# Attention phase: the duplication of the selected key rows into the upper half of kT moved from the Vector engine to GpSimd

A Trainium2 kernel in raw Bass, reviewed for correctness before it was run.

## The reference

~~~python
import numpy as np
import jax
import jax.numpy as jnp
def _softmax(x, axis=-1):
    return jax.nn.softmax(x, axis=axis)
def _gelu(x):
    return jax.nn.gelu(x, approximate=True)
def _silu(x):
    return jax.nn.silu(x)
def _sigmoid(x):
    return jax.nn.sigmoid(x)
def _layernorm(x, axis=-1, eps=1e-05):
    m = jnp.mean(x, axis=axis, keepdims=True)
    v = jnp.var(x, axis=axis, keepdims=True)
    return (x - m) / jnp.sqrt(v + eps)
def _scatter_add(tgt, idx, src, axis=0):
    return tgt.at[idx].add(src)
def _segment_sum(src, seg, n):
    return jax.ops.segment_sum(src, seg, n)
kernel_name = 'mk_lm_tower_d1_tok_ids2048_r4_06c1e6'
def setup_inputs(seed: int=0):
    np.random.seed(seed)
    _w = jnp.asarray
    def _rec_inputs():
        import jax
        import jax.numpy as jnp
        _rk = jax.random.key(seed)
        x = jax.random.randint(jax.random.fold_in(_rk, 1), (16, 512), 0, 127990, jnp.int32)
        return x
    x = _rec_inputs()
    def _L0_tok_setup():
        import jax, jax.numpy as jnp
        import numpy as np
        VOCAB = 32000
        EMBED = 512
        N_TRAIN = 64
        BATCH, SEQ = (4, 1024)
        key = jax.random.key(seed)
        k1, k2, k3, k4 = jax.random.split(key, 4)
        x = jax.random.randint(k1, (BATCH, SEQ), 0, VOCAB, dtype=jnp.int64 if jax.config.jax_enable_x64 else jnp.int32)
        W = jax.random.normal(k2, (VOCAB, EMBED), dtype=jnp.float32)
        delta_values = jax.random.normal(k3, (N_TRAIN * EMBED,), dtype=jnp.float32)
        token_indices = jnp.sort(jax.random.randint(k4, (N_TRAIN,), 0, VOCAB, dtype=jnp.int32))
        return {'x': x, 'W': W, 'delta_values': delta_values, 'token_indices': token_indices}
    _L0_tok_all = _L0_tok_setup()
    _L0_tok_in = {k: v for k, v in _L0_tok_all.items() if k in ('W', 'delta_values', 'token_indices')}
    del _L0_tok_all
    def _L0_attn_setup():
        import jax, jax.numpy as jnp
        import numpy as np
        import math
        HIDDEN = 512
        NUM_HEADS = 16
        NUM_KV_HEADS = 8
        HEAD_DIM = HIDDEN // NUM_HEADS
        ROPE_THETA = 1000000.0
        SPARSITY_RATIO = 0.5
        VISION_SPARSITY_RATIO = 0.4
        BATCH = 2
        SEQ = 512
        def rotate_half(x):
            h = x.shape[-1] // 2
            return jnp.concatenate([-x[..., h:], x[..., :h]], axis=-1)
        key = jax.random.key(seed)
        ks = jax.random.split(key, 12)
        s = 1.0 / math.sqrt(HIDDEN)
        return {'hidden_states': jax.random.normal(ks[0], (BATCH, SEQ, HIDDEN), jnp.float32), 'Wq': jax.random.normal(ks[1], (HIDDEN, NUM_HEADS * HEAD_DIM), jnp.float32) * s, 'bq': jax.random.normal(ks[2], (NUM_HEADS * HEAD_DIM,), jnp.float32) * 0.01, 'Wk': jax.random.normal(ks[3], (HIDDEN, NUM_KV_HEADS * HEAD_DIM), jnp.float32) * s, 'bk': jax.random.normal(ks[4], (NUM_KV_HEADS * HEAD_DIM,), jnp.float32) * 0.01, 'Wv': jax.random.normal(ks[5], (HIDDEN, NUM_KV_HEADS * HEAD_DIM), jnp.float32) * s, 'bv': jax.random.normal(ks[6], (NUM_KV_HEADS * HEAD_DIM,), jnp.float32) * 0.01, 'Wo': jax.random.normal(ks[7], (NUM_HEADS * HEAD_DIM, HIDDEN), jnp.float32) * s, 'bo': jax.random.normal(ks[8], (HIDDEN,), jnp.float32) * 0.01, 'Wr': jax.random.normal(ks[9], (HIDDEN, NUM_HEADS), jnp.float32) * s, 'br': jax.random.normal(ks[10], (NUM_HEADS,), jnp.float32) * 0.01}
    _L0_attn_all = _L0_attn_setup()
    _L0_attn_in = {k: v for k, v in _L0_attn_all.items() if k in ('Wq', 'bq', 'Wk', 'bk', 'Wv', 'bv', 'Wo', 'bo', 'Wr', 'br')}
    del _L0_attn_all
    def _L0_ffn_setup():
        import jax, jax.numpy as jnp
        import numpy as np
        L, N, E, H, K = (512, 8, 512, 2048, 8)
        key = jax.random.key(seed)
        ks = jax.random.split(key, 6)
        return {'x': jax.random.normal(ks[0], (L, N, E), dtype=jnp.float32), 'proj1': jax.random.normal(ks[1], (H, E), dtype=jnp.float32) * 0.02, 'proj1_bias': jax.random.normal(ks[2], (H,), dtype=jnp.float32) * 0.02, 'proj2': jax.random.normal(ks[3], (E, H), dtype=jnp.float32) * 0.02, 'proj2_bias': jax.random.normal(ks[4], (E,), dtype=jnp.float32) * 0.02, 'gate_w': jax.random.normal(ks[5], (E, K), dtype=jnp.float32)}
    _L0_ffn_all = _L0_ffn_setup()
    _L0_ffn_in = {k: v for k, v in _L0_ffn_all.items() if k in ('proj1', 'proj1_bias', 'proj2', 'proj2_bias', 'gate_w')}
    del _L0_ffn_all
    return {'x': x, 'L0_tok_W': _L0_tok_in['W'], 'L0_tok_delta_values': _L0_tok_in['delta_values'], 'L0_tok_token_indices': _L0_tok_in['token_indices'], 'L0_attn_Wq': _L0_attn_in['Wq'], 'L0_attn_bq': _L0_attn_in['bq'], 'L0_attn_Wk': _L0_attn_in['Wk'], 'L0_attn_bk': _L0_attn_in['bk'], 'L0_attn_Wv': _L0_attn_in['Wv'], 'L0_attn_bv': _L0_attn_in['bv'], 'L0_attn_Wo': _L0_attn_in['Wo'], 'L0_attn_bo': _L0_attn_in['bo'], 'L0_attn_Wr': _L0_attn_in['Wr'], 'L0_attn_br': _L0_attn_in['br'], 'L0_ffn_proj1': _L0_ffn_in['proj1'], 'L0_ffn_proj1_bias': _L0_ffn_in['proj1_bias'], 'L0_ffn_proj2': _L0_ffn_in['proj2'], 'L0_ffn_proj2_bias': _L0_ffn_in['proj2_bias'], 'L0_ffn_gate_w': _L0_ffn_in['gate_w']}
def reference(x, L0_tok_W, L0_tok_delta_values, L0_tok_token_indices, L0_attn_Wq, L0_attn_bq, L0_attn_Wk, L0_attn_bk, L0_attn_Wv, L0_attn_bv, L0_attn_Wo, L0_attn_bo, L0_attn_Wr, L0_attn_br, L0_ffn_proj1, L0_ffn_proj1_bias, L0_ffn_proj2, L0_ffn_proj2_bias, L0_ffn_gate_w):
    import jax
    import jax.numpy as jnp
    def _L0_tok_ref(x, W, delta_values, token_indices):
        import jax, jax.numpy as jnp
        import numpy as np
        VOCAB = 32000
        EMBED = 512
        N_TRAIN = 64
        BATCH, SEQ = (4, 1024)
        delta = delta_values.reshape(EMBED, N_TRAIN).T
        W_eff = W.at[token_indices].add(delta)
        return W_eff[x]
    def _L0_attn_ref(hidden_states, Wq, bq, Wk, bk, Wv, bv, Wo, bo, Wr, br):
        import jax, jax.numpy as jnp
        import numpy as np
        import math
        HIDDEN = 512
        NUM_HEADS = 16
        NUM_KV_HEADS = 8
        HEAD_DIM = HIDDEN // NUM_HEADS
        ROPE_THETA = 1000000.0
        SPARSITY_RATIO = 0.5
        VISION_SPARSITY_RATIO = 0.4
        BATCH = 2
        SEQ = 512
        def rotate_half(x):
            h = x.shape[-1] // 2
            return jnp.concatenate([-x[..., h:], x[..., :h]], axis=-1)
        bsz, q_len, _ = hidden_states.shape
        q = (hidden_states @ Wq + bq).reshape(bsz, q_len, NUM_HEADS, HEAD_DIM).transpose(0, 2, 1, 3)
        k = (hidden_states @ Wk + bk).reshape(bsz, q_len, NUM_KV_HEADS, HEAD_DIM).transpose(0, 2, 1, 3)
        v = (hidden_states @ Wv + bv).reshape(bsz, q_len, NUM_KV_HEADS, HEAD_DIM).transpose(0, 2, 1, 3)
        pos = jnp.arange(q_len, dtype=jnp.float32)
        inv_freq = 1.0 / ROPE_THETA ** (jnp.arange(0, HEAD_DIM, 2, dtype=jnp.float32) / HEAD_DIM)
        freqs = pos[:, None] * inv_freq[None, :]
        emb = jnp.concatenate([freqs, freqs], axis=-1)
        cos = jnp.cos(emb)[None, None, :, :]
        sin = jnp.sin(emb)[None, None, :, :]
        q = q * cos + rotate_half(q) * sin
        k = k * cos + rotate_half(k) * sin
        n_rep = NUM_HEADS // NUM_KV_HEADS
        k = jnp.repeat(k, n_rep, axis=1)
        v = jnp.repeat(v, n_rep, axis=1)
        routing = jax.nn.sigmoid(hidden_states @ Wr + br).transpose(0, 2, 1)
        ratio = VISION_SPARSITY_RATIO if q_len > 128 else SPARSITY_RATIO
        topk = max(1, min(int(q_len * ratio), q_len))
        _, idx = jax.lax.top_k(routing, topk)
        mask = jax.vmap(jax.vmap(lambda i: jnp.zeros((q_len,), bool).at[i].set(True)))(idx)
        scores = jnp.einsum('bhqd,bhkd->bhqk', q, k) / math.sqrt(HEAD_DIM)
        sparse = jnp.where(mask[:, :, None, :], scores, -jnp.inf)
        probs = jax.nn.softmax(sparse.astype(jnp.float32), axis=-1).astype(q.dtype)
        out = jnp.einsum('bhqk,bhkd->bhqd', probs, v)
        out = out.transpose(0, 2, 1, 3).reshape(bsz, q_len, NUM_HEADS * HEAD_DIM)
        return out @ Wo + bo
    def _L0_ffn_ref(x, proj1, proj1_bias, proj2, proj2_bias, gate_w):
        import jax, jax.numpy as jnp
        import numpy as np
        L, N, E, H, K = (512, 8, 512, 2048, 8)
        dst = jnp.argmax(jnp.einsum('lne,ek->lnk', x, gate_w), axis=-1)
        h = jax.nn.gelu(jnp.einsum('lne,he->lnh', x, proj1) + proj1_bias, approximate=False)
        out = jnp.einsum('lnh,eh->lne', h, proj2) + proj2_bias
        del dst
        return out
    h = _L0_tok_ref(x, L0_tok_W, L0_tok_delta_values, L0_tok_token_indices)
    h = h + _L0_attn_ref(_layernorm(h, axis=-1), L0_attn_Wq, L0_attn_bq, L0_attn_Wk, L0_attn_bk, L0_attn_Wv, L0_attn_bv, L0_attn_Wo, L0_attn_bo, L0_attn_Wr, L0_attn_br)
    h = h + _L0_ffn_ref(_layernorm(h, axis=-1), L0_ffn_proj1, L0_ffn_proj1_bias, L0_ffn_proj2, L0_ffn_proj2_bias, L0_ffn_gate_w)
    return h
_drawn_inputs = setup_inputs
def setup_inputs(seed=0):
    import zlib
    import numpy as np
    out = dict(_drawn_inputs(seed))
    spreads = {}
    factors = {'L0_tok_delta_values': 3.21,
     'L0_attn_bq': 32.691,
     'L0_attn_bk': 64.0,
     'L0_attn_bv': 5.715,
     'L0_attn_bo': 6.513,
     'L0_ffn_proj1_bias': 5.832,
     'L0_ffn_proj2_bias': 3.252}
    for name, (base, spread) in spreads.items():
        noise = np.random.default_rng([zlib.crc32(name.encode()), seed]).standard_normal(out[name].shape)
        drawn = base * np.exp(spread * noise) if base else spread * noise
        out[name] = jnp.asarray(drawn.astype(out[name].dtype))
    for name, factor in factors.items():
        out[name] = (out[name] * factor).astype(out[name].dtype)
    return out
~~~

## The kernel before

This version passed the check below.

Parts that the change does not touch are left out, as marked.

~~~python
from contextlib import ExitStack
import numpy as np
import concourse.bass as bass
from concourse import mybir
F32 = mybir.dt.float32
F32R = mybir.dt.float32r
I32 = mybir.dt.int32
ALU = mybir.AluOpType
ACT = mybir.ActivationFunctionType
AX = mybir.AxisListType
P = 128
B, S, D = 16, 512, 512
V = 32000
NTRAIN = 64
T = S // P
C = D // P
NH, NKV, HD = 16, 8, 32
KEEP = int(S * 0.4)
HALF = KEEP // 2
QKV = (NH + 2 * NKV) * HD
ROPE = (NH + NKV) * HD
SCALE = float(HD) ** -0.5
H = 2048
HC = H // P
EPS = 1e-5
GROUP = P // NH
NG = B // GROUP
class Event:
    def __init__(self, ctx, nc, name, per, base=0):
        self.sem, self.per, self.base = ctx.enter_context(nc.semaphore(name)), per, base
    def start(self, eng):
        if self.base:
            eng.sem_inc(self.sem, self.base)
    def wait(self, eng, i, n):
        assert n + self.base >= 1, "a wait that might be against zero"
# ... lines 36 to 45 left out
def embed_phase(nc, keep, a, scr):
    with ExitStack() as ctx:
        sb = lambda name, shape, dt=F32: ctx.enter_context(nc.sbuf_tensor(name, shape, dt))
# ... lines 49 to 74 left out
        ps_delta = [ctx.enter_context(nc.psum_tensor(f"ps_delta{t}", [P, D], F32)) for t in range(T)]
        ps_xT = [ctx.enter_context(nc.psum_tensor(f"ps_xT0{n}", [P, C, P], F32)) for n in range(2)]
        ps_route = ctx.enter_context(nc.psum_tensor("ps_route", [NH, S], F32))
        ps_ids = ctx.enter_context(nc.psum_tensor("ps_ids", [P, B * T], F32))
        passed = ev("passed")
        ids_in = ev("ids_in")
        small_in = ev("small_in")
# ... lines 82 to 116 left out
        with nc.Block() as block:
# ... lines 118 to 161 left out
            def _(pool):
# ... lines 163 to 171 left out
                def front(i, m):
                    h_ready.wait(pool, i, -T)
                    pool.tensor_copy(ids_now[:, m, :], id_col[:, bass.ds(i * T, T)]).then_inc(ids_now_ready.sem, 1)
                    ids_now_ready.wait(pool, i, 1)
                    pool.sem_inc(passed.sem)
                    for t in range(T):
                        pool.indirect_dma_start(out=rows[:, m, t, :], out_offset=None, in_=a["W"],
                                                in_offset=bass.IndirectOffsetOnAxis(ap=ids_now[:, m, t:t + 1], axis=0)
                                                ).then_inc(gathered[m][t].sem, 16)
                def body(i, m, more):
# ... lines 182 to 188 left out
                    product_ready.wait(pool, i, 1)
                    pool.sem_inc(passed.sem)
                    pool.tensor_scalar(shift[:, m], shift[:, m], -1.0, None, ALU.mult).then_inc(shift_ready.sem, 1)
                    pool.tensor_copy(keep["rstd"][:, bass.ds(i * T, T)], rstd[:, m])
# ... lines 193 to 195 left out
            def _(dve):
# ... lines 197 to 224 left out
                def body(i, m, more):
# ... lines 226 to 238 left out
                    stats_ready.wait(dve, i, T)
                    dve.sem_inc(passed.sem)
                    for t in range(T):
                        dve.bn_aggr(mean_var[:, m, t, :], stats[:, t, :]).then_inc(var_ready.sem, 1)
# ... lines 243 to 304 left out
def choose_phase(nc, keep, a):
    with ExitStack() as ctx:
        sb = lambda name, shape, dt=F32: ctx.enter_context(nc.sbuf_tensor(name, shape, dt))
        ev = lambda name, per=1, base=0: Event(ctx, nc, name, per, base)
        ROUNDS = -(-KEEP // 8)
        REST = KEEP - 8 * (ROUNDS - 1)
        TAKEN, BEYOND = -1.0, 2.0
# ... lines 312 to 319 left out
        ps_pos = [ctx.enter_context(nc.psum_tensor(f"ps_pos{g}", [P, T, P], F32)) for g in range(NG)]
# ... lines 321 to 380 left out
def attend_phase(nc, keep, scr):
    with ExitStack() as ctx:
        sb = lambda name, shape, dt=F32: ctx.enter_context(nc.sbuf_tensor(name, shape, dt))
        ps = lambda name: ctx.enter_context(nc.psum_tensor(name, [P, 512], F32))
        ev = lambda name, per=1, base=0: Event(ctx, nc, name, per, base)
        ident, wqkv, wo = keep["ident"], keep["wqkv"], keep["wo"]
        NP = NH // 2
        NQ = NH // 4
# ... lines 389 to 398 left out
        sel = sb("sel", [P, T, 2, KEEP], F32R)
        kT = sb("kT", [P, 2, 2 * KEEP], F32R)
        vT = sb("vT", [P, 2, 2 * KEEP])
        v = [sb(f"v{n}", [HALF, 2, 2, P], F32R) for n in range(4)]
# ... lines 403 to 413 left out
        ps_o, ps_k, ps_q, ps_m = ps("ps_o"), ps("ps_k"), ps("ps_q"), ps("ps_m")
        passed = ev("passed_a")
        v_zeroed = ev("v_zeroed")
        h_in = ev("h_in", 16)
# ... lines 418 to 426 left out
        q_ready = ev("q_ready", T, 2)
        k_turned = ev("k_turned", T)
        kvhi_ready = ev("kvhi_ready", T)
        kvlo_ready = ev("kvlo_ready", T, 2)
        sel_ready = ev("sel_ready", NP * T)
        picked = ev("picked", NP * T, T)
        kTa_ready = ev("kTa_ready", NP, 1)
        kTb_ready = ev("kTb_ready", NP)
        vT_ready = ev("vT_ready", NP, 1)
        vt_ready = ev("vt_ready", NP)
        v_ready = ev("v_ready", NH)
        q4hi_ready = ev("q4hi_ready", NH)
        q4_ready = ev("q4_ready", NH, 2)
        qt_ready = ev("qt_ready", NH, 2)
        qT_ready = ev("qT_ready", NH, 1)
        s_ready = ev("s_ready", 2 * NH)
        max_ready = ev("max_ready", 2 * NH)
        exp_ready = ev("exp_ready", T * NH, 1)
        pt_ready = ev("pt_ready", 2 * NH)
        phi_ready = ev("phi_ready", 2 * NH)
        plo_ready = ev("plo_ready", 2 * NH, 2)
        pv_ready = ev("pv_ready", NH, 4)
        oT_ready = ev("oT_ready", NQ)
        share_ready = ev("share_ready", NQ)
        ot_ready = ev("ot_ready", NQ)
        attn_ready = ev("attn_ready", NQ)
        at_ready = ev("at_ready", NQ)
        ahi_ready = ev("ahi_ready", NQ)
        alo_ready = ev("alo_ready", NQ, 1)
        proj_ready = ev("proj_ready", T)
        h2_ready = ev("h2_ready", T, T)
        h2_stored = ev("h2_stored", 16 * T, 16)
        tile = lambda t: slice(P * t, P * (t + 1))
        part = lambda s: slice(HALF * s, HALF * (s + 1))
        p_turned = lambda b: ps_p[b][0:HALF, :].rearrange("p (s q) -> p s q", s=2)
        kv_bank = [ps_k, ps_k, ps_s[0], ps_k]
        q_bank = [ps_q, ps_q, ps_s[1], ps_q]
        out_bank = [*ps_s, *ps_p]
        misc = {("v", 0): (alo_ready, 0)}
        before = (v_ready, 2)
        for n in range(NH + 4):
            if n % 2 and n + 1 < NH:
                misc["v", (n + 1) // 2] = before
                before = (v_ready, n + 3)
            if n >= 6 and n % 4 == 2:
                misc["back", n // 4 - 1] = before
                before = (alo_ready, n // 4)
            if n >= 5 and n % 4 == 1:
                misc["out", n // 4 - 1] = before
                before = (attn_ready, n // 4)
        def batches(eng, body, front):
            front(0)
            with eng.Fori(0, B - 1) as i:
                body(i, i + 1)
            body(B - 1, None)
        with nc.Block() as block:
            @block.sync
            def _(sp):
                h2_stored.start(sp)
                def front(j):
                    xn_ready.wait(sp, j, 0)
                    sum_ready.wait(sp, j, 0)
                    sp.dma_start(h[:], scr["h"][bass.ds(j, 1)].rearrange("o (t p) d -> p (o t) d", p=P)
                                 ).then_inc(h_in.sem, 16)
                def body(i, j):
                    if j is not None:
                        front(j)
                    for t in range(T):
                        h2_ready.wait(sp, i, t + 1)
                        sp.dma_start(scr["h2"][bass.ds(i, 1), tile(t), :].rearrange("o p d -> p (o d)"),
                                     h2[:, t, :]).then_inc(h2_stored.sem, 16)
                batches(sp, body, front)
                sp.wait_ge(h2_stored.sem, 16 * (B * T + 1))
            @block.gpsimd
            def _(pool):
                sum_ready.start(pool)
                for n in range(4):
                    pool.memset(v[n][:].bitcast(F32), 0.0).then_inc(v_zeroed.sem, 1)
                pool.memset(vT[0:64, :, :], 0.0).then_inc(v_zeroed.sem, 1)
                q4_ready.start(pool)
                def front(j):
                    for t in range(T):
                        bias_ready.wait(pool, j, 2 * (t + 1))
                        q_ready.wait(pool, j, t + 1 - 2)
                        for n, (lo, k) in enumerate(((0, NH), (NH, NKV))):
                            view = lambda m: (m[:, t % 2, HD * lo:HD * (lo + k)]
                                              .rearrange("p (h two d) -> p h two d", two=2, d=HD // 2))
                            for half in range(2):
                                sin = keep["sin"][:, t:t + 1, n, HD // 2 * half:HD // 2 * (half + 1)]
                                last = pool.tensor_tensor(view(turn2)[:, :, half, :], view(x)[:, :, 1 - half, :],
                                                          sin.to_broadcast([P, k, HD // 2]), ALU.mult)
                        last.then_inc(turn2_ready.sem, 1)
                    q_ready.wait(pool, j, T)
                    quads(j, 0)
                    quads(j, 1)
                def quads(i, hd):
                    qt_ready.wait(pool, i, hd + 1 - 2)
                    q4_ready.wait(pool, i, hd + 1 - 2)
                    src = q[:, :, HD * hd:HD * (hd + 1)].unsqueeze(2).to_broadcast([P, T, 2, HD])
                    pool.sem_inc(passed.sem)
                    pool.tensor_copy(q4[:, hd % 2, :, 0:2, :].bitcast(F32R), src).then_inc(q4hi_ready.sem, 1)
                    q4hi_ready.wait(pool, i, hd + 1)
                    pool.tensor_tensor(q4[:, hd % 2, :, 2:4, :], src, q4[:, hd % 2, :, 0:2, :],
                                       ALU.subtract).then_inc(q4_ready.sem, 1)
                def body(i, j):
                    for hd in range(2, NH):
                        quads(i, hd)
                        if hd == 4:
                            h_in.wait(pool, i, 16)
                            h2_stored.wait(pool, i, 0)
                        if 4 <= hd < 4 + T:
                            pool.tensor_tensor(h2[:, hd - 4, :], h[:, hd - 4, :], keep["bo"][:],
                                               ALU.add).then_inc(sum_ready.sem, 1)
                    if j is not None:
                        front(j)
                batches(pool, body, front)
            @block.scalar
            def _(act):
                exp_ready.start(act)
                kTa_ready.start(act)
                qT_ready.start(act)
                def x_hi(j, t):
                    xt_ready.wait(act, j, t + 1)
                    act.activation(xT[0][:, :, tile(t)], ps_k[:].rearrange("p (c s) -> p c s", c=C),
                                   ACT.Copy).then_inc(xhi_ready.sem, 1)
                def kv_hi(j, t):
                    k_turned.wait(act, j, t + 1)
                    src = x[:, t % 2, NH * HD:QKV].rearrange("p (s g d) -> p s g d", s=2, d=HD)
                    act.activation(kv[:, t, :, :, 0, :].rearrange("p g s d -> p s g d"), src,
                                   ACT.Copy).then_inc(kvhi_ready.sem, 1)
                def k_rows(i, g):
                    picked.wait(act, i, T * (g + 1))
                    act.activation(kT[0:64, g % 2, :], ps_k[0:64, 0:2 * KEEP], ACT.Copy).then_inc(kTa_ready.sem, 1)
                def q_rows(i, hd):
                    qt_ready.wait(act, i, hd + 1)
                    act.activation(qT[:, hd % 2, :], ps_q[:], ACT.Copy).then_inc(qT_ready.sem, 1)
                def exps(i, hd):
                    for s in range(2):
                        max_ready.wait(act, i, 2 * hd + s + 1)
                        for t in (2 * s, 2 * s + 1):
                            act.activation(prob[:, hd % 2, t, :], ps_s[s][:, KEEP * (t % 2):KEEP * (t % 2 + 1)],
                                           ACT.Exp, bias=nmax[:, hd % 2, t:t + 1],
                                           accum_out=total[:, hd, t:t + 1]).then_inc(exp_ready.sem, 1)
                def p_hi(i, hd):
                    pv_ready.wait(act, i, hd + 1 - 2)
                    for b in range(2):
                        pt_ready.wait(act, i, 2 * hd + b + 1)
                        act.activation(pT[0][:, hd % 2, :, 256 * b:256 * (b + 1)], p_turned(b),
                                       ACT.Copy).then_inc(phi_ready.sem, 1)
                def out_rows(i, c):
                    pv_ready.wait(act, i, 4 * (c + 1))
                    act.activation(oT[:], ps_o[:], ACT.Copy).then_inc(oT_ready.sem, 1)
                def a_hi(i, c):
                    at_ready.wait(act, i, c + 1)
                    act.activation(aT[0][:, c, :], ps_m[:], ACT.Copy).then_inc(ahi_ready.sem, 1)
                def front(j):
                    for t in range(T):
                        x_hi(j, t)
                    for t in range(T):
                        kv_hi(j, t)
                    opening(j)
                def opening(j):
                    q_rows(j, 0)
                    k_rows(j, 0)
                    q_rows(j, 1)
                    exps(j, 0)
                def body(i, j):
                    for n in range(NH):
                        p_hi(i, n)
                        if n % 2 == 0 and n + 2 < NH:
                            q_rows(i, n + 2)
                        if n + 1 < NH:
                            exps(i, n + 1)
                        if n % 2 and n + 2 < NH:
                            q_rows(i, n + 2)
                        if n % 2 == 0 and n + 2 < NH:
                            k_rows(i, n // 2 + 1)
                        if n >= 4 and n % 4 == 0:
                            out_rows(i, n // 4 - 1)
                        if n >= 6 and n % 4 == 2:
                            a_hi(i, n // 4 - 1)
                        if j is not None and n >= 7 and n % 2:
                            if n < 15:
                                x_hi(j, (n - 7) // 2)
                            else:
                                kv_hi(j, 0)
                    out_rows(i, NQ - 1)
                    if j is not None:
                        kv_hi(j, 1)
                    a_hi(i, NQ - 1)
                    if j is not None:
                        kv_hi(j, 2)
                        kv_hi(j, 3)
                        opening(j)
                batches(act, body, front)
            @block.vector
            def _(dve):
                xn_ready.start(dve)
                xlo_ready.start(dve)
                q_ready.start(dve)
                plo_ready.start(dve)
                kvlo_ready.start(dve)
                alo_ready.start(dve)
                h2_ready.start(dve)
                dve.wait_ge(v_zeroed.sem, 5)
                vT_ready.start(dve)
                def norm(j, t):
                    if t < 2:
                        q_ready.wait(dve, j, 0)
                    xt_ready.wait(dve, j, t + 1 - 2)
                    dve.tensor_scalar(xn[:, t % 2, :], h[:, t, :], keep["mean"][:, bass.ds(j * T + t, 1)],
                                      keep["rstd"][:, bass.ds(j * T + t, 1)], ALU.subtract,
                                      ALU.mult).then_inc(xn_ready.sem, 1)
                def x_lo(j, t):
                    xhi_ready.wait(dve, j, t + 1)
                    dve.tensor_tensor(xT[1][:, :, tile(t)], ps_k[:].rearrange("p (c s) -> p c s", c=C),
                                      xT[0][:, :, tile(t)].bitcast(F32), ALU.subtract).then_inc(xlo_ready.sem, 1)
                def biases(j, t, n):
                    kvlo_ready.wait(dve, j, t + 1 - 2)
                    qkv_ready.wait(dve, j, 2 * t + n + 1)
                    bank = (kv_bank, q_bank)[n][t]
                    lo, k = ((NH, NKV), (0, NH))[n]
                    at = slice(HD * lo, HD * lo + 512)
                    dve.tensor_tensor(x[:, t % 2, at], bank[:], keep["bqkv"][:, at], ALU.add).then_inc(bias_ready.sem, 1)
                    at = slice(HD * lo, HD * (lo + k))
                    bias_ready.wait(dve, j, 2 * t + n + 1)
                    dve.tensor_tensor(turn1[:, t % 2, at].rearrange("p (h d) -> p h d", d=HD),
                                      x[:, t % 2, at].rearrange("p (h d) -> p h d", d=HD),
                                      keep["cos"][:, t:t + 1, 1 - n, :].to_broadcast([P, k, HD]),
                                      ALU.mult).then_inc(turn1_ready.sem, 1)
                def rotated(j, t):
                    turn2_ready.wait(dve, j, t + 1)
                    turn1_ready.wait(dve, j, 2 * (t + 1))
                    q4_ready.wait(dve, j, 0)
                    at = slice(NH * HD, ROPE)
                    dve.tensor_tensor(x[:, t % 2, at], turn1[:, t % 2, at], turn2[:, t % 2, at],
                                      ALU.add).then_inc(k_turned.sem, 1)
                    at = slice(0, NH * HD)
                    dve.tensor_tensor(q[:, t, :], turn1[:, t % 2, at], turn2[:, t % 2, at],
                                      ALU.add).then_inc(q_ready.sem, 1)
                    kvhi_ready.wait(dve, j, t + 1)
                    k_turned.wait(dve, j, t + 1)
                    view = lambda z: kv[:, t, :, :, z, :].rearrange("p g s d -> p s g d")
                    dve.tensor_tensor(view(1), x[:, t % 2, NH * HD:QKV].rearrange("p (s g d) -> p s g d", s=2, d=HD),
                                      view(0).bitcast(F32), ALU.subtract).then_inc(kvlo_ready.sem, 1)
                def select(i, g, tiles):
                    for t in tiles:
                        picked.wait(dve, i, T * g + t + 1 - T)
                        for n in range(2):
                            last = dve.tensor_scalar(sel[:, t, n, :], keep["iota"][:],
                                                     keep["pos"][:, t, bass.ds(i * NH + 2 * g + n, 1)], None,
                                                     ALU.is_equal)
                        last.then_inc(sel_ready.sem, 1)
                def kv_rows(i, g):
                    picked.wait(dve, i, T * (g + 1))
                    dve.tensor_copy(vT[64:128, g % 2, :], ps_k[64:128, 0:2 * KEEP]).then_inc(vT_ready.sem, 1)
                    kTa_ready.wait(dve, i, g + 1)
                    dve.tensor_copy(kT[64:128, g % 2, :], kT[0:64, g % 2, :]).then_inc(kTb_ready.sem, 1)
                def v_cols(i, g):
                    vt_ready.wait(dve, i, g + 1)
                    for hd in (2 * g, 2 * g + 1):
                        n = hd % 4
                        pv_ready.wait(dve, i, hd + 1 - 4)
                        src = ps_m[0:HALF, 256 * (hd % 2):256 * (hd % 2) + 256].rearrange("p (s x) -> p s x", s=2)
                        dve.tensor_copy(v[n][:, :, :, HD * n:HD * (n + 1)],
                                        src[:, :, 64:128].rearrange("p s (l d) -> p s l d", l=2)
                                        ).then_inc(v_ready.sem, 1)
                def maxima(i, hd):
                    for s in range(2):
                        s_ready.wait(dve, i, 2 * hd + s + 1)
                        dve.tensor_reduce(nmax[:, hd % 2, 2 * s:2 * s + 2],
                                          ps_s[s][:, 0:2 * KEEP].rearrange("p (t k) -> p t k", t=2), AX.X,
                                          ALU.max, negate=True).then_inc(max_ready.sem, 1)
                def p_lo(i, hd):
                    for b in range(2):
                        phi_ready.wait(dve, i, 2 * hd + b + 1)
                        at = slice(256 * b, 256 * (b + 1))
                        dve.tensor_tensor(pT[1][:, hd % 2, :, at], p_turned(b), pT[0][:, hd % 2, :, at].bitcast(F32),
                                          ALU.subtract).then_inc(plo_ready.sem, 1)
                def shares(i, c):
                    exp_ready.wait(dve, i, 16 * (c + 1))
                    dve.reciprocal(share[:, 4 * c:4 * c + 4, :], total[:, 4 * c:4 * c + 4, :]).then_inc(share_ready.sem, 1)
                def normalised(i, c):
                    share_ready.wait(dve, i, c + 1)
                    ot_ready.wait(dve, i, c + 1)
                    dve.tensor_tensor(attn[:].rearrange("p t (n d) -> p t n d", n=4),
                                      ps_m[:].rearrange("p (t n d) -> p t n d", t=T, n=4),
                                      share[:, 4 * c:4 * c + 4, :].rearrange("p n t -> p t n").unsqueeze(3)
                                      .to_broadcast([P, T, 4, HD]), ALU.mult).then_inc(attn_ready.sem, 1)
                def a_lo(i, c):
                    ahi_ready.wait(dve, i, c + 1)
                    dve.tensor_tensor(aT[1][:, c, :], ps_m[:], aT[0][:, c, :].bitcast(F32),
                                      ALU.subtract).then_inc(alo_ready.sem, 1)
                def front(j):
                    h_in.wait(dve, j, 16)
                    norm(j, 0)
                    norm(j, 1)
                    x_lo(j, 0)
                    norm(j, 2)
                    x_lo(j, 1)
                    norm(j, 3)
                    x_lo(j, 2)
                    x_lo(j, 3)
                    for t in range(T):
                        biases(j, t, 0)
                        biases(j, t, 1)
                        if t:
                            rotated(j, t - 1)
                    rotated(j, T - 1)
                    select(j, 0, range(T))
                    kv_rows(j, 0)
                    v_cols(j, 0)
                    maxima(j, 0)
                def rows_out(i, t):
                    if t == 0:
                        sum_ready.wait(dve, i, T)
                    proj_ready.wait(dve, i, t + 1)
                    dve.tensor_tensor(h2[:, t, :], out_bank[t][:], h2[:, t, :], ALU.add).then_inc(h2_ready.sem, 1)
                def body(i, j):
                    select(i, 1, range(T))
                    for n in range(NH):
                        if n + 1 < NH:
                            maxima(i, n + 1)
                        p_lo(i, n)
                        if n >= 4 and n % 4 == 0:
                            shares(i, n // 4 - 1)
                        if n % 2 and n + 1 < NH:
                            v_cols(i, (n + 1) // 2)
                        if n % 2 == 0 and n + 2 < NH:
                            kv_rows(i, n // 2 + 1)
                        if n >= 6 and n % 4 == 2:
                            a_lo(i, n // 4 - 1)
                        if n >= 5 and n % 4 == 1:
                            normalised(i, n // 4 - 1)
                        if n + 3 < NH:
                            if n % 2 == 0 and n + 4 < NH:
                                select(i, n // 2 + 2, (0, 1))
                            elif n % 2:
                                select(i, (n + 3) // 2, (2, 3))
                        if j is not None:
                            if 6 <= n <= 12 and n % 2 == 0:
                                if n == 6:
                                    h_in.wait(dve, j, 16)
                                norm(j, (n - 6) // 2)
                            if 7 <= n <= 13 and n % 2:
                                x_lo(j, (n - 7) // 2)
                            if n >= 14:
                                biases(j, n - 14, 0)
                                biases(j, n - 14, 1)
                    shares(i, NQ - 1)
                    if j is not None:
                        rotated(j, 0)
                        biases(j, 2, 0)
                    normalised(i, NQ - 1)
                    if j is not None:
                        biases(j, 2, 1)
                        rotated(j, 1)
                    a_lo(i, NQ - 1)
                    if j is not None:
                        biases(j, 3, 0)
                        biases(j, 3, 1)
                        rotated(j, 2)
                        rotated(j, 3)
                        select(j, 0, range(T))
                    rows_out(i, 0)
                    rows_out(i, 1)
                    if j is not None:
                        kv_rows(j, 0)
                        v_cols(j, 0)
                        maxima(j, 0)
                    rows_out(i, 2)
                    rows_out(i, 3)
                batches(dve, body, front)
            @block.tensor
            def _(pe):
                xt_ready.start(pe)
                picked.start(pe)
                qt_ready.start(pe)
                pv_ready.start(pe)
                def turn_x(j, t):
                    xn_ready.wait(pe, j, t + 1)
                    xlo_ready.wait(pe, j, t)
                    for c in range(C):
                        last = pe.transpose(ps_k[:, tile(c)], xn[:, t % 2, tile(c)], ident[:])
                    last.then_inc(xt_ready.sem, 1)
                def project(j, t, n):
                    xlo_ready.wait(pe, j, t + 1)
                    if t == 2:
                        exp_ready.wait(pe, j, 0)
                    elif t == 0:
                        (kTa_ready, qT_ready)[n].wait(pe, j, 0)
                        xlo_ready.wait(pe, j, T)
                    else:
                        bias_ready.wait(pe, j, 2 * (t // 2) + n + 1)
                    at = (slice(512, 1024), slice(0, 512))[n]
                    for c in range(C):
                        last = product(pe, (kv_bank, q_bank)[n][t][:], [m[:, c, tile(t)] for m in xT],
                                       [m[:, c, at] for m in wqkv], c == 0, c == C - 1)
                    last.then_inc(qkv_ready.sem, 1)
                def pick(i, j, g):
                    if g == 0:
                        kvlo_ready.wait(pe, i, T)
                    elif g >= 5 and j is not None:
                        xlo_ready.wait(pe, j, g - 4)
                    else:
                        kTa_ready.wait(pe, i, g)
                        vT_ready.wait(pe, i, g)
                    for t in range(T):
                        sel_ready.wait(pe, i, T * g + t + 1)
                        pe.matmul(ps_k[:, 0:2 * KEEP], kv[:, t, g, :, :, :].rearrange("p s l d -> p (s l d)"),
                                  sel[:, t, :, :].rearrange("p n k -> p (n k)"), start=(t == 0),
                                  stop=(t == T - 1)).then_inc(picked.sem, 1)
                def turn_v(i, g):
                    e, n = misc["v", g]
                    e.wait(pe, i, n)
                    vT_ready.wait(pe, i, g + 1)
                    for n in range(2):
                        for s in range(2):
                            at = 256 * n + 128 * s
                            last = pe.transpose(ps_m[0:HALF, at:at + P],
                                                vT[:, g % 2, KEEP * n + HALF * s:KEEP * n + HALF * (s + 1)], ident[:])
                    last.then_inc(vt_ready.sem, 1)
                def turn_q(i, hd):
                    if hd:
                        qT_ready.wait(pe, i, hd)
                    else:
                        bias_ready.wait(pe, i, 2 * T)
                    q4_ready.wait(pe, i, hd + 1)
                    for t in range(T):
                        last = pe.transpose(ps_q[:, tile(t)], q4[:, hd % 2, t, :, :].rearrange("p n d -> p (n d)"), ident[:])
                    last.then_inc(qt_ready.sem, 1)
                def scores(i, hd):
                    qT_ready.wait(pe, i, hd + 1)
                    kTa_ready.wait(pe, i, hd // 2 + 1)
                    kTb_ready.wait(pe, i, hd // 2 + 1)
                    for t in range(T):
                        if t % 2 == 0:
                            if hd:
                                exp_ready.wait(pe, i, T * (hd - 1) + t + 2)
                            else:
                                h2_ready.wait(pe, i, t // 2 + 1 - T)
                        mm = pe.matmul(ps_s[t // 2][:, KEEP * (t % 2):KEEP * (t % 2 + 1)], qT[:, hd % 2, tile(t)],
                                       kT[:, hd // 2 % 2, KEEP * (hd % 2):KEEP * (hd % 2 + 1)], start=True, stop=True)
                        if t % 2:
                            mm.then_inc(s_ready.sem, 1)
                def turn_p(i, hd):
                    for b in range(2):
                        exp_ready.wait(pe, i, T * hd + 2 * b + 2)
                        plo_ready.wait(pe, i, 2 * hd + b + 1 - 2)
                        if hd == 0:
                            h2_ready.wait(pe, i, b + 3 - T)
                        for s in range(2):
                            for t in range(2):
                                last = pe.transpose(p_turned(b)[:, s, tile(t)], prob[:, hd % 2, 2 * b + t, part(s)], ident[:])
                        last.then_inc(pt_ready.sem, 1)
                def values(i, hd):
                    n = hd % 4
                    v_ready.wait(pe, i, hd + 1)
                    plo_ready.wait(pe, i, 2 * hd + 2)
                    if n == 0 and hd:
                        oT_ready.wait(pe, i, hd // 4)
                    for s in range(2):
                        last = product(pe, ps_o[:], [v[n][:, s, l, :] for l in range(2)], [m[:, hd % 2, s, :] for m in pT],
# ... lines 890 to 924 left out
                def body(i, j):
                    for n in range(NH):
# ... lines 927 to 941 left out
                        if j is not None:
                            if 7 <= n <= 13 and n % 2:
                                kTa_ready.wait(pe, i, (n + 1) // 2 + 1)
                                vT_ready.wait(pe, i, (n + 1) // 2 + 1)
                                turn_x(j, (n - 7) // 2)
# ... lines 947 to 970 left out
def ffn_phase(nc, ident, a, scr, out):
    with ExitStack() as ctx:
        sb = lambda name, shape, dt=F32: ctx.enter_context(nc.sbuf_tensor(name, shape, dt))
        ps = lambda name: ctx.enter_context(nc.psum_tensor(name, [P, 512], F32))
        ev = lambda name, per=1, base=0: Event(ctx, nc, name, per, base)
        RING, LAG = 4, 3
# ... lines 977 to 994 left out
        PIECES, EARLY = 16, 4
# ... lines 996 to 1001 left out
        set_ready = ev("set_ready")
        passed = ev("passed_f")
        h_in = ev("h_in_f", 16)
        stats_ready = ev("stats_ready_f", T)
# ... lines 1006 to 1039 left out
        with nc.Block() as block:
# ... lines 1041 to 1111 left out
            def _(dve):
# ... lines 1113 to 1121 left out
                def moments(i):
# ... lines 1123 to 1125 left out
                    stats_ready.wait(dve, i, T)
                    dve.sem_inc(passed.sem)
                    for t in range(T):
                        dve.bn_aggr(mean_var[:, t, :], stats[:, t, :]).then_inc(var_ready.sem, 1)
# ... lines 1130 to 1216 left out
def program(nc, a, out, stop=9):
    scr_of = lambda name, shape: nc.dram_tensor(name, shape, F32, kind="Internal").ap()
# ... lines 1219 to 1221 left out
    with ExitStack() as ctx:
        sb = lambda name, shape, dt=F32: ctx.enter_context(nc.sbuf_tensor(name, shape, dt))
# ... lines 1224 to 1230 left out
        with nc.sbuf_tensor("logits", [P, NG, S], F32) as keep["logit"]:
# ... lines 1232 to 1235 left out
    if stop > 3:
        with ExitStack() as ctx:
            ident = ctx.enter_context(nc.sbuf_tensor("ident_f", [P, P], F32))
# ... lines 1239 to 1264 left out
def kernel(**inputs):
# ... lines 1266 to 1269 left out
    a = {name[3:]: nc.dram_tensor(name, list(array.shape), mybir.dt.from_np(array.dtype), kind="ExternalInput").ap()
         for name, array in arrays.items()}
    out = nc.dram_tensor("out", [B, S, D], F32, kind="ExternalOutput").ap()
# ... lines 1273 to 1275 left out
~~~

## The change

Scores need the 64 selected key rows twice, in partitions 0-63 and 64-127 of `kT`. The Vector engine made the second copy in `kv_rows`, waiting there for ScalarE's copy of the first half. The change gives that copy to GpSimd as `k_again`, once per key-value group, after the two `quads` of the same group. The Vector engine keeps only the value rows (`v_rows`) and no longer stalls on `kTa_ready`.

~~~diff
--- before.py
+++ after.py
@@ -518,8 +518,13 @@
                         last.then_inc(turn2_ready.sem, 1)
                     q_ready.wait(pool, j, T)
                     quads(j, 0)
                     quads(j, 1)
+                    k_again(j, 0)
+                def k_again(i, g):
+                    kTa_ready.wait(pool, i, g + 1)
+                    pool.sem_inc(passed.sem)
+                    pool.tensor_copy(kT[64:128, g % 2, :], kT[0:64, g % 2, :]).then_inc(kTb_ready.sem, 1)
                 def quads(i, hd):
                     qt_ready.wait(pool, i, hd + 1 - 2)
                     q4_ready.wait(pool, i, hd + 1 - 2)
                     src = q[:, :, HD * hd:HD * (hd + 1)].unsqueeze(2).to_broadcast([P, T, 2, HD])
@@ -530,8 +535,10 @@
                                        ALU.subtract).then_inc(q4_ready.sem, 1)
                 def body(i, j):
                     for hd in range(2, NH):
                         quads(i, hd)
+                        if hd % 2:
+                            k_again(i, hd // 2)
                         if hd == 4:
                             h_in.wait(pool, i, 16)
                             h2_stored.wait(pool, i, 0)
                         if 4 <= hd < 4 + T:
@@ -676,13 +683,11 @@
                             last = dve.tensor_scalar(sel[:, t, n, :], keep["iota"][:],
                                                      keep["pos"][:, t, bass.ds(i * NH + 2 * g + n, 1)], None,
                                                      ALU.is_equal)
                         last.then_inc(sel_ready.sem, 1)
-                def kv_rows(i, g):
+                def v_rows(i, g):
                     picked.wait(dve, i, T * (g + 1))
                     dve.tensor_copy(vT[64:128, g % 2, :], ps_k[64:128, 0:2 * KEEP]).then_inc(vT_ready.sem, 1)
-                    kTa_ready.wait(dve, i, g + 1)
-                    dve.tensor_copy(kT[64:128, g % 2, :], kT[0:64, g % 2, :]).then_inc(kTb_ready.sem, 1)
                 def v_cols(i, g):
                     vt_ready.wait(dve, i, g + 1)
                     for hd in (2 * g, 2 * g + 1):
                         n = hd % 4
@@ -733,9 +738,9 @@
                         if t:
                             rotated(j, t - 1)
                     rotated(j, T - 1)
                     select(j, 0, range(T))
-                    kv_rows(j, 0)
+                    v_rows(j, 0)
                     v_cols(j, 0)
                     maxima(j, 0)
                 def rows_out(i, t):
                     if t == 0:
@@ -752,9 +757,9 @@
                             shares(i, n // 4 - 1)
                         if n % 2 and n + 1 < NH:
                             v_cols(i, (n + 1) // 2)
                         if n % 2 == 0 and n + 2 < NH:
-                            kv_rows(i, n // 2 + 1)
+                            v_rows(i, n // 2 + 1)
                         if n >= 6 and n % 4 == 2:
                             a_lo(i, n // 4 - 1)
                         if n >= 5 and n % 4 == 1:
                             normalised(i, n // 4 - 1)
@@ -790,9 +795,9 @@
                         select(j, 0, range(T))
                     rows_out(i, 0)
                     rows_out(i, 1)
                     if j is not None:
-                        kv_rows(j, 0)
+                        v_rows(j, 0)
                         v_cols(j, 0)
                         maxima(j, 0)
                     rows_out(i, 2)
                     rows_out(i, 3)
~~~

## The check

The check is the build for the chip, then a run in the instruction-level simulator with its race detector on. The run must end, and the outputs must be finite and agree with the reference within bounds. The ways it can end:

A. it passes
B. a data race: two accesses to the same memory (SBUF, PSUM or DRAM) that nothing orders, a PSUM bank conflict among them
C. a semaphore race: a wait that different increments can meet, or an increment or clear that is not ordered with a wait and can change what the wait sees
D. deadlock or hang: instructions wait on each other for ever, whether the build finds the cycle, the simulator stops, or the run times out
E. NaN or inf turns up in an output or on the way
F. wrong values: finite, but they differ from the reference by more than the check allows
G. a read of memory that was never written or still holds another tile's data, or an access out of bounds
H. the build refuses the kernel: no space, an operand or instruction that the hardware rules do not allow, or a check of the builder such as low-precision accumulation
I. the chip stops the program with an error

## The review, before the run

**Counts.** `front(j)` calls `k_again(j, 0)`. In `body`, `if hd % 2: k_again(i, hd // 2)` runs for hd = 3, 5, ..., 15, so g = 1..7. That is 8 increments of `kTb_ready` per batch, matching `ev("kTb_ready", NP)` with NP = 8, and 128 over 16 batches. `batches` calls `front(0)` once and `front(i + 1)` in the loop, so g = 0 runs once per batch. The last body adds g = 1..7 only. All increments come from one engine in order. All three calls of `kv_rows` are renamed.

**kT, write after read against PE.** `k_again(g)` overwrites slot g % 2, last read by scores of heads 2g-4 and 2g-3. It waits for `kTa_ready` g+1. ScalarE's `k_rows(g)` runs in its trip n = 2g-2 after `exps(i, n + 1)`. That waits for the maxima of head 2g-1, and so for scores through head 2g-1. The old reads are finished. For g = 0 of the next batch, `opening(j)` follows `exps(15)`.

**kT lower half, write after read against GpSimd.** ScalarE rewrites slot g % 2 in `k_rows(g + 2)`. Before that, `exps(2g)` waited for scores of head 2g, which waited for `kTb_ready` g+1. GpSimd's read has ended. The same chain orders successive GpSimd writes of one slot.

**Deadlock, the least trusted place.** The copy now sits in GpSimd's queue behind `quads(2g + 1)`, which needs `turn_q(2g - 1)`. `scores(2g)` needs qT of head 2g, so `turn_q(2g - 1)` is ahead of it in PE order. `k_again(g)` also needs `k_rows(g)`, behind `q_rows(2g)` and `exps(2g - 1)`. These need `quads(2g)` and `k_again(g - 1)`, both issued earlier.

In the other direction, `quads(2g + 2)` now waits behind `k_again(g)`. Its consumer `turn_q(2g + 2)` needs `q_rows(2g + 1)`, which ScalarE already issues after `k_rows(g)`. No new cycle appears there, even with part of PE's body unseen.

**Next batch's h.** `pick` for g >= 5 waits for `xlo_ready` of batch j, hence the load of h, hence the fourth `sum_ready`, issued at hd = 7. Ahead of that sum in `body` stand `k_again(1)` to `k_again(3)`, whose picks do not wait on batch j. `k_again(5)` comes at hd = 11, after all sums.

The `h2_stored` wait at hd = 4 depends on `rows_out(i-1, 3)`, behind `maxima(i, 0)` and so behind `k_again(i, 0)`, which the earlier `front` issued. `rotated(j, 0)` needs `quads(15)` and the first turn2. `quads(15)` now stands behind `k_again(6)`, and the first turn2 behind `k_again` 6 and 7, neither of which needs `rotated`.

**What the Vector engine lost.** In `v_rows` it no longer learns that ScalarE has read `ps_k[0:64]`. Its next whole-bank reads of `ps_k` are `x_lo`, which waits for `xhi_ready`, and `biases`, which waits for `qkv_ready`. PE protects its own writes with explicit `kTa_ready` and `vT_ready` waits, or with `xlo_ready`. The concurrent reads `ps_k[0:64]` and `ps_k[64:128]` are in different quadrants and overlapped before. The nmax reuse is still held by PE's `exp_ready` wait, or by `kTa_ready` for head 0. pT[1] is held by `pv_ready` through `phi_ready`.

**Operands.** Both sides are SBUF, so the Trainium skill's PSUM page, which bars GpSimd from PSUM, does not apply. Shape is 64 partitions by 2*KEEP = 400, starting at 0 and 64, F32R to F32R. GpSimd already writes F32R in `quads`, and copying already rounded values changes nothing. Less certain is whether the builder takes an F32R input and shifted partitions on this engine. The GPSIMD page speaks of Pool instructions reading partitions another core wrote. Here the producer is ScalarE, behind a semaphore. `passed` is only counted, by an existing pattern.

**Uninitialised reads.** Each lower half is written before its copy, and scores wait for both halves.

A 0.87, B 0.03, C 0.01, D 0.03, E 0.005, F 0.015, G 0.005, H 0.03, I 0.005.

Forecast: A.

## The result

The version failed with a data race.

~~~text
RaceCondition: Serialization hazard (Pool instruction with Q7 core 4 writing SBUF partitions 64-79 then Pool instruction with Q7 core 0 writing SBUF partitions 64-79): the earlier instruction is Pool instruction #196 and engine Pool is only synchronized with Pool instructions through #195 when the current instruction issues; two Q7 cores both reading, or both writing, the same 16 SBUF partitions at the same time can corrupt data and hang the Pool engine (seen on trn2 hardware). Make the Pool engine wait for the earlier instruction's completion before it issues the current one.
Earlier instruction:
I-1318 :  PL TensorTensor wait:S[q4hi_ready]>=2 out=[dt.float32@q4_set+576:[[1024, 128], [128, 4], [1, 64]]] in=[dt.float32@q_a_set+32:[[2048, 128], [512, 4], [0, 2], [1, 32]], dt.float32@q4_set+512:[[1024, 128], [128, 4], [1, 64]]] op=AluOpType.subtract  update:S[q4_ready]++1
Current instruction:
I-1321 :  PL TensorCopy out=[dt.float32r@kT_set+52224:[[816, 64], [1, 408]]] in=[dt.float32r@kT_set:[[816, 64], [1, 408]]]  update:S[kTb_ready]++1
~~~

## The repair

A later version passed the same check. Against the failing version:

~~~diff
--- before.py
+++ after.py
@@ -515,21 +515,23 @@
                                 sin = keep["sin"][:, t:t + 1, n, HD // 2 * half:HD // 2 * (half + 1)]
                                 last = pool.tensor_tensor(view(turn2)[:, :, half, :], view(x)[:, :, 1 - half, :],
                                                           sin.to_broadcast([P, k, HD // 2]), ALU.mult)
                         last.then_inc(turn2_ready.sem, 1)
                     q_ready.wait(pool, j, T)
                     quads(j, 0)
                     quads(j, 1)
                     k_again(j, 0)
                 def k_again(i, g):
+                    q4_ready.wait(pool, i, 2 * g + 2)
                     kTa_ready.wait(pool, i, g + 1)
                     pool.sem_inc(passed.sem)
                     pool.tensor_copy(kT[64:128, g % 2, :], kT[0:64, g % 2, :]).then_inc(kTb_ready.sem, 1)
+                    kTb_ready.wait(pool, i, g + 1)
                 def quads(i, hd):
                     qt_ready.wait(pool, i, hd + 1 - 2)
                     q4_ready.wait(pool, i, hd + 1 - 2)
                     src = q[:, :, HD * hd:HD * (hd + 1)].unsqueeze(2).to_broadcast([P, T, 2, HD])
                     pool.sem_inc(passed.sem)
                     pool.tensor_copy(q4[:, hd % 2, :, 0:2, :].bitcast(F32R), src).then_inc(q4hi_ready.sem, 1)
                     q4hi_ready.wait(pool, i, hd + 1)
                     pool.tensor_tensor(q4[:, hd % 2, :, 2:4, :], src, q4[:, hd % 2, :, 0:2, :],
                                        ALU.subtract).then_inc(q4_ready.sem, 1)
~~~

## Which parts matter

Each of these was run through the same check:

- only the part of the repair at lines 524 to 524 (from `kTa_ready.wait(pool, i, g + 1)`) of the failing version: failed with a data race, as before
- only the part of the repair at lines 527 to 527 (from `def quads(i, hd):`) of the failing version: failed with a data race, as before

## Why

**The fault.** The new copy is a partition-shifting GpSimd instruction placed between ordinary GpSimd instructions, with no wait for the completion of the Pool instruction in front of it and, behind it, none for its own.

`pool.tensor_copy(kT[64:128, g % 2, :], kT[0:64, g % 2, :])` reads partitions 0-63 and writes 64-127. The message has Q7 core 0 writing partitions 64-79 for this copy. That fits a core that takes its own 16 input partitions, 0-15, and stores them 64 higher. The instruction in front of it covers all 128 partitions without a shift, and there core 4 writes partitions 64-79. Two cores may therefore write the same 16 partitions at the same time.

The two instructions share no bytes: one writes `q4`, the other `kT`. The hazard is per 16-partition group and not per address. The Trainium skill's "GPSIMD Engine Reference" says that a core starts its share of the next Pool instruction while other cores may still be writing the previous output. Program order therefore does not separate them.

**Which instructions.** The earlier one carries `S[q4hi_ready]>=2`, reads `q_a_set+32` and writes `q4_set+576`. With HD = 32 and 512 elements per slot, that is the subtract of `quads` for head 1. `q4hi_ready` has no base and rises by 16 per batch, so a value of 2 means batch 0, from the unrolled `front(0)`. The current one writes `kT_set+52224`. That is 64 * 816, so partition 64, slot 0: `k_again(0, 0)`.

**Why nothing orders them.**
- `q4hi_ready.wait(pool, i, hd + 1)` sits before the subtract. It covers the copy to `q4`, which fits the message's "through #195". The subtract is #196, and nothing on GpSimd waits for its `q4_ready` before the copy.
- `k_again` waits only for `kTa_ready`, ScalarE's copy. In `opening`, `k_rows(j, 0)` stands after `q_rows(j, 0)` and before `q_rows(j, 1)`. By ScalarE's order it therefore implies that `quads` of head 0 is done, and not that head 1 is. PE's order of `pick` and `turn_q` is left out of the print, but the message's "through #195" shows that it does not supply the missing order here.
- In `body` ScalarE's order has the same shape. `k_rows` of group g follows `q_rows(2g)`, while the instruction in front of the copy belongs to head 2g+1.

**The repair.** It adds two waits, one on each side of the copy.
- `q4_ready.wait(pool, i, 2 * g + 2)` holds the copy until the subtract of head 2g+1 has completed. This removes the pair in the message.
- `kTb_ready.wait(pool, i, g + 1)` holds the next Pool instruction until the copy has completed. Without it, core 4 may start on partitions 64-79 of the next instruction while core 0 still writes there. At hd = 5 and hd = 7 the `h2` sum follows `k_again` directly. After `front`, `quads(i, 2)` waits only for `qt_ready` and `q4_ready`, and neither carries the copy's completion.

The runs of parts decide that both are needed: each wait alone still failed with a data race. With only the second, the pair in the message stays open by the code. With only the first, the trailing side stays open. The messages of those two runs are not printed, so that assignment comes from reading the code.

The repair is a cure. It waits for real completions, which is what the message asks for. The rest of the change, including the rename to `v_rows` and the counts of `kTb_ready`, is unchanged in the passing version and has no part in the fault.

**Not settled.** The check stopped at the first pair, so how many other trips would be reported is not shown. Whether moving the copy back to the Vector engine would serve better is not shown either. No run gives a time for either version.

## On a chip

By the tool message, yes: two Q7 cores both writing the same 16 partitions "can corrupt data and hang the Pool engine (seen on trn2 hardware)". The skill's GPSIMD page supports the missing order between consecutive Pool instructions, but the harm when both only write rests on the message alone. How often this kernel would hit it is not shown.

## The review in hindsight

The review went wrong at: "The GPSIMD page speaks of Pool instructions reading partitions another core wrote. Here the producer is ScalarE, behind a semaphore." For hazards it checked the data dependencies of the copy. It named the Pool instructions before and after the copy when it looked for a deadlock, but did not ask which cores touch partitions 64-127 in each.

It had noticed the unusual feature, "shifted partitions on this engine", but treated it as a question of what the builder accepts. In the printed GpSimd code of this phase no other instruction moves data between partitions. That made its neighbours worth a check.

The code shows the gap. `k_again` directly follows the subtract of `quads`, whose `q4_ready` it never awaits. The review traced `k_rows(g)` behind `q_rows(2g)`, which shows that `kTa_ready` reaches head 2g; nothing printed makes it reach head 2g+1, though part of PE's order is left out. That a clash of two writes to different tensors counts as a hazard is known here from the message.

A smaller slip: "2*KEEP = 400" should be 408, since KEEP is 204, as the message's access pattern also shows. It had no effect on the forecast. The counts were right, and the passing version keeps the same placement of the copy, so the reasoning against a deadlock was not contradicted.

## What to carry to other kernels

When work moves to GpSimd, look for an instruction whose input and output start at different partitions, because a Q7 core may then touch partitions that another core serves in the neighbouring instructions. Where the wait is on another engine's semaphore, check that its chain reaches the earlier Pool instruction's completion; here `kTa_ready` did not. Here either wait alone still failed.
